# A change to a kernel

A Trainium2 kernel in raw Bass. Each change is traced through the code before it is run; then its result is given, and at the end why.

## The inputs

The reference program's inputs, by name, type and shape:

~~~text
L0_attn_x: float32 [2, 1024, 256]
L0_attn_Wq: float32 [256, 256]
L0_attn_Wk: float32 [256, 256]
L0_attn_Wv: float32 [256, 256]
L0_attn_Wo: float32 [256, 256]
L0_ffn_w_gate_up: float32 [2048, 256]
L0_ffn_w_down: float32 [256, 1024]
L1_attn_Wq: float32 [2048, 256]
L1_attn_Wk: float32 [512, 256]
L1_attn_Wv: float32 [512, 256]
L1_attn_Wo: float32 [256, 2048]
L1_attn_Wkc: float32 [32, 128]
L1_attn_Wgslc: float32 [16, 256]
L1_attn_Wgswa: float32 [16, 256]
L1_ffn_w_gate: float32 [1024, 256]
L1_ffn_w_up: float32 [1024, 256]
L1_ffn_w_down: float32 [256, 1024]
L2_attn_W_in: float32 [256, 4640]
L2_attn_b_in: float32 [4640]
L2_attn_conv_w: float32 [2560, 4]
L2_attn_conv_b: float32 [2560]
L2_attn_A_log: float32 [32]
L2_attn_D_param: float32 [32]
L2_attn_dt_bias: float32 [32]
L2_attn_norm_w: float32 [2048]
L2_attn_W_out: float32 [2048, 256]
L2_attn_b_out: float32 [256]
L2_attn_mup_vector: float32 [4640]
L2_ffn_w1: float32 [704, 256]
L2_ffn_w2: float32 [704, 256]
L2_ffn_w3: float32 [256, 704]
L3_attn_Ws: float32 [256, 32]
L3_attn_Wa: float32 [256, 32]
L3_attn_Wo: float32 [256, 256]
L3_attn_bo: float32 [256]
L3_ffn_router_w: float32 [256, 16]
L3_ffn_W1: float32 [16, 256, 512]
L3_ffn_W2: float32 [16, 512, 256]
~~~

## The kernel

This version passes the check below. Parts that the changes do not touch are left out, as marked.

~~~python
import numpy as np
from contextlib import ExitStack
import concourse.bass as bass
from concourse import mybir
F32 = mybir.dt.float32
U32 = mybir.dt.uint32
I32 = mybir.dt.int32
F32R = mybir.dt.float32r
ALU = mybir.AluOpType
ACT = mybir.ActivationFunctionType
AX = mybir.AxisListType
T = 2048
NT = 16
D = 256
NEG = -1.0e30
X0, XNT0, CONST0, WA0, WF0, WK0, EX0, END = 0, 4096, 8192, 9216, 22224, 28672, 52000, 53200
# ... lines 17 to 19 left out
class Signal:
    def __init__(self, sem, base):
        self.sem, self.base = sem, base
class Waits:
    def __init__(self, engine):
        self.engine, self.had = engine, {}
    def wait_ge(self, signal, n):
        n = n + signal.base if n > 0 else 0
        if n > self.had.get(signal.sem.name, 0):
            self.had[signal.sem.name] = n
            self.engine.wait_ge(signal.sem, n)
class Slots:
    def __init__(self, n):
        self.n, self.at, self.freed = n, -1, [None] * n
    def take(self, name, count):
        self.at = (self.at + 1) % self.n
        before, self.freed[self.at] = self.freed[self.at], (name, count)
        return self.at, before
class Order:
    def __init__(self):
        self.steps, self.count, self.no = [], {}, {}
    def add(self, *step):
        n = self.count.get(step[0], 0)
        self.count[step[0]] = n + 1
        self.no[step] = n
        self.steps.append(step)
class Tally:
    def __init__(self):
        self.n, self.at = 0, {}
    def add(self, *key):
        self.n += 1
        self.at[key] = self.n
class Net:
    def __init__(self, nc, ctx, ins, outs):
# ... lines 54 to 57 left out
        with nc.sbuf_tensor("back", [128, END - R0], F32) as self.back:
            pass
        self.rounded = ctx.enter_context(nc.sbuf_tensor("rounded", [128, END - R0], F32R))
        self.PS = ctx.enter_context(nc.psum_tensor("ps", [128, 8, 512], F32))
# ... lines 62 to 64 left out
        self.X = self.sb(X0, 16, 256)
        self.XNT = self.sb(XNT0, 2, 2048)
        self.ident = self.sb(CONST0, 128)
# ... lines 68 to 73 stand in the diff
            self.sems[name] = self.ctx.enter_context(self.nc.semaphore(name))
            self.made[name] = 0
        base = self.made[name]
        self.made[name] += total
        return Signal(self.sems[name], base)
# ... lines 79 to 91 left out
    def sb(self, at, *shape):
        if at >= R0:
            return self.view(self.back, at - R0, shape)
        return self.view(self.front, at, shape)
class Stage:
    def pe(self, e, w):
        pass
    def act(self, e, w):
        pass
    def dve(self, e, w):
        pass
    def pool(self, e, w):
        pass
    def sp(self, e, w):
        pass
class Barrier(Stage):
    def __init__(self, net):
        self.all = net.flag("all_done", 4)
    def pe(self, e, w):
        e.drain().then_inc(self.all.sem, 1)
        w.wait_ge(self.all, 4)
    def act(self, e, w):
        e.drain().then_inc(self.all.sem, 1)
        w.wait_ge(self.all, 4)
    def dve(self, e, w):
        e.drain().then_inc(self.all.sem, 1)
        w.wait_ge(self.all, 4)
    def pool(self, e, w):
        e.drain().then_inc(self.all.sem, 1)
        w.wait_ge(self.all, 4)
    def sp(self, e, w):
        w.wait_ge(self.all, 4)
class Begin(Stage):
    def __init__(self, net):
        self.net = net
        self.x = [net.flag("x_in%d" % g, 16) for g in range(4)]
        self.blank = net.flag("blank", 2)
        self.const = net.flag("consts", 2)
    def pe(self, e, w):
        w.wait_ge(self.const, 2)
    def act(self, e, w):
        w.wait_ge(self.const, 2)
    def dve(self, e, w):
        w.wait_ge(self.const, 2)
    def pool(self, e, w):
# ... lines 137 to 142 stand in the diff
        e.affine_select(out=k.ident, in_=k.ident, compare_op=ALU.not_equal, fill=1.0, base=0, pattern=[[-1, 128]],
                        channel_multiplier=1).then_inc(self.const.sem, 1)
        e.affine_select(out=k.mask, in_=k.mask, compare_op=ALU.is_ge, fill=NEG, base=0, pattern=[[-1, 128]],
                        channel_multiplier=1).then_inc(self.const.sem, 1)
        w.wait_ge(self.const, 2)
    def sp(self, e, w):
        for g in range(4):
            x = slice(4 * g, 4 * g + 4)
            e.dma_start(self.net.X[:, x, :], self.net.ins["x"][:, x, :]).then_inc(self.x[g].sem, 16)
class Load(Stage):
    def __init__(self, net, name, pairs, more=0):
        self.net, self.pairs = net, pairs
        self.total = 16 * (len(pairs) + more)
        self.arrived = net.flag(name, self.total)
    def sp(self, e, w):
# ... lines 158 to 199 stand in the diff
            e.bn_stats(self.st[:, i, :], X[:, i, :]).then_inc(self.stat.sem, 1)
# ... lines 201 to 234 stand in the diff
        self.m = net.flag("f_mul", 32)
        self.d = net.flag("f_down", 8)
        self.x = net.flag("f_added", 8)
    def pe(self, e, w):
        PS, XNT = self.net.PS, self.net.XNT
        w.wait_ge(self.load.arrived, self.load.total)
        for step in self.order.steps:
            n = self.order.no[step]
            if step[0] == "up":
# ... lines 244 to 246 left out
                for k in range(2):
                    t = e.matmul(PS[:, n % 2, :], self.Wgu[:, k, f * 128:f * 128 + 128], XNT[:, k, tok],
                                 start=(k == 0), stop=(k == 1))
                t.then_inc(self.g.sem, 1)
                w.wait_ge(self.m, n - 1)
                for k in range(2):
# ... lines 253 to 273 stand in the diff
            n = self.order.no[step]
            if step[0] == "up":
                _, tt, f = step
                w.wait_ge(self.s, n + 1)
                w.wait_ge(self.u, n + 1)
# ... lines 279 to 290 stand in the diff
        self.blank = net.flag("z_blank", 1)
        self.done = net.flag("z_done", 2)
    def dve(self, e, w):
        e.memset(self.h.KS.bitcast(F32), 0.0).then_inc(self.blank.sem, 1)
    def pool(self, e, w):
        net, h = self.net, self.h
# ... lines 297 to 302 left out
        e.drain().then_inc(self.done.sem, 1)
# ... lines 304 to 309 left out
class Heads0(Stage):
    def __init__(self, net):
        self.net = net
        sb, sbr = net.sb, net.sbr
# ... lines 314 to 317 left out
        self.Wd = sb(WA0 + 3072, 8, 256)
# ... lines 319 to 327 left out
        at = WK0
# ... lines 329 to 333 left out
        self.work = at + 19200
        self.PT = [sb(at + 19200 + 2048 * i, 4, 512) for i in range(2)]
        self.load = Load(net, "w_attn", [(self.W[0][0], "l0_wq"), (self.W[0][1], "l0_wqs"), (self.W[1][0], "l0_wk"),
                                         (self.W[1][1], "l0_wks"), (self.Wv, "l0_wv"), (self.Wo, "l0_wo"),
                                         (self.Tc, "l0_tc"), (self.Ts, "l0_ts")])
    def plan(self, net, ffn):
        self.ffn = ffn
        order = self.order = Order()
# ... lines 342 to 393 left out
        for step in order.steps:
# ... lines 395 to 449 left out
        i, before = self.slot[key]
# ... lines 451 to 467 left out
    def pe(self, e, w):
        net, PS, XNT, P = self.net, self.net.PS, self.net.XNT, self.products
        w.wait_ge(self.load.arrived, self.load.total)
        w.wait_ge(self.scaled, 2)
        for step in self.order.steps:
# ... lines 473 to 568 left out
    def act(self, e, w):
        PS, A = self.net.PS, self.activations
# ... lines 571 to 573 left out
        for step in self.order.steps:
# ... lines 575 to 620 left out
    def dve(self, e, w):
        D, X = self.results, self.net.X
        w.wait_ge(self.load.arrived, self.load.total)
        for step in self.order.steps:
# ... lines 625 to 687 left out
    def pool(self, e, w):
        G = self.pooled
        for step in self.order.steps:
# ... lines 691 to 721 left out
        for step in self.order.steps:
# ... lines 723 to 728 left out
class Heads1(Stage):
    def __init__(self, net):
        self.net = net
        sb = net.sb
# ... lines 733 to 737 left out
        self.tmp = [sb(EX0 + 512 * i, 512) for i in range(2)]
# ... lines 739 to 744 left out
        work = WK0 + 13568
# ... lines 746 to 749 left out
        self.load = Load(net, "w_attn", [(self.Wk, "l1_wk"), (self.Wv, "l1_wv"), (self.Tc, "l1_tc"), (self.Ts, "l1_ts"),
                                         (self.Wg, "l1_wg"), (self.Wq, "l1_wq")])
        self.late = Load(net, "w_attn_out", [(self.Wo, "l1_wo")])
    def plan(self, net, ffn, Wd):
        self.ffn, self.Wd = ffn, Wd
        order = self.order = Order()
# ... lines 756 to 758 left out
        def beside(G, qt):
# ... lines 760 to 770 left out
        rest, now, end = [], [], None
        for n, (G, qt) in enumerate(units):
            for h in range(4):
# ... lines 774 to 777 left out
                if h == 0:
# ... lines 779 to 781 left out
                    now, rest = now[:cut], now[cut:]
# ... lines 783 to 797 left out
        for step in order.steps:
# ... lines 799 to 857 left out
        before = self.slot[key][1]
# ... lines 859 to 871 left out
    def turned(self, step):
# ... lines 873 to 877 left out
    def pe(self, e, w):
        net, PS, XNT, P = self.net, self.net.PS, self.net.XNT, self.products
        w.wait_ge(self.load.arrived, self.load.total)
        for step in self.order.steps:
# ... lines 882 to 944 left out
    def act(self, e, w):
        PS, A = self.net.PS, self.activations
        for step in self.order.steps:
# ... lines 948 to 980 left out
    def dve(self, e, w):
        X, D = self.net.X, self.results
        for step in self.order.steps:
# ... lines 984 to 1035 left out
    def pool(self, e, w):
        S = self.pooled
        for step in self.order.steps:
            kind = step[0]
            if kind == "proj":
# ... lines 1041 to 1044 left out
                e.tensor_tensor(dst, dst, self.tmp[self.order.no[step] % 2], ALU.add).then_inc(S.sem, 1)
# ... lines 1046 to 1054 left out
    def sp(self, e, w):
        w.wait_ge(self.products, self.pn["score", 55, 3])
        e.dma_start(self.Wd, self.net.ins["l1_wd"]).then_inc(self.ffn.arrived.sem, 16)
class Clear(Stage):
    def __init__(self, net):
        self.net = net
        self.zero = net.sb(CONST0 + 784, 128)
        self.blank = net.flag("clear_blank", 1)
        self.done = net.flag("clear_done", 16)
    def pool(self, e, w):
        e.memset(self.zero, 0.0).then_inc(self.blank.sem, 1)
# ... lines 1066 to 1069 left out
class Mamba(Stage):
    def __init__(self, net):
        self.net = net
        sb, m = net.sb, net.misc
        self.Win = sb(WA0, 2, 4640)
        self.Wout = sb(WA0 + 9280, 16, 256)
# ... lines 1076 to 1081 left out
        self.vec = sb(m, 204)
        v = self.vec
        self.mup, self.bin, self.cw, self.cb, self.Dv, self.nw = (v[:, 0:36], v[:, 36:72], v[:, 72:152], v[:, 152:172],
# ... lines 1085 to 1091 stand in the diff
        self.XC = [sb(WA0 + 13376, 2, 1024), sb(WK0 + 8208, 2, 1024)]
        self.sq = [sb(WA0 + 16192 + 512 * i, 512) for i in range(2)]
        self.rs = [sb(EX0 + 1024 + 8 * i, 8) for i in range(2)]
        self.mhalf = sb(EX0 + 1048, 8)
        self.pair = net.sbr(EX0 + 1056, 64)
        self.XD = sb(WK0 + 10256, 8, 256)
        self.LT = sb(WK0 + 12304, 4, 8, 128)
        self.Y = sb(WK0 + 16400, 2, 1024)
        self.CP = sb(WK0 + 18448, 1024)
        self.R = net.sbr(WK0 + 19472, 2048)
        self.Z = [sb(WK0 + 21520 + 512 * i, 512) for i in range(2)]
# ... lines 1103 to 1110 stand in the diff
        self.read = net.flag("b_read", 1)
    def dve(self, e, w):
        m = self.mem
        w.wait_ge(m.load.arrived, m.load.total)
        e.tensor_tensor(m.bm, m.bin, m.mup, ALU.mult)
        e.drain().then_inc(self.read.sem, 1)
    def pool(self, e, w):
        net, m = self.net, self.mem
        for i in range(4):
            e.tensor_copy(m.ident4[:, i * 128:i * 128 + 128], net.ident)
        w.wait_ge(m.load.arrived, m.load.total)
        w.wait_ge(self.read, 1)
        for i in range(NT):
            e.tensor_tensor(net.X[:, i, :], net.X[:, i, :], m.bout, ALU.add)
class MambaSteps(Stage):
    def __init__(self, net, mem):
        self.net, self.m = net, mem
        s = net.flag
        self.mm = s("d_mm", 1)
        self.lin = s("d_lin", 5)
        self.exp = s("d_exp", 2)
        self.chain = s("d_chain", 24)
        self.a_in = s("d_a_in", 1)
        self.a = s("d_a", 1)
        self.turned = s("d_turned", 4)
        self.r = s("d_rows", 4)
        self.prod = s("d_products", 17)
        self.high = s("d_high", 4)
# ... lines 1139 to 1144 stand in the diff
                             start=(k == 0), stop=(k == 1))
        t.then_inc(self.mm.sem, 1)
        w.wait_ge(self.a, 1)
        W1 = net.sb(WK0 + 512, 16, 32)
        for j in range(4):
            w.wait_ge(self.r, j - 1)
            for i in range(4):
                t = e.transpose(net.PS[0:32, 2 + j % 2, i * 128:i * 128 + 128], W1[:, j * 4 + i, :], net.ident)
            t.then_inc(self.turned.sem, 1)
    def act(self, e, w):
        net, m = self.net, self.m
        W1, W2 = net.sb(WK0 + 512, 16, 32), net.sb(WK0 + 1024, 16, 32)
        w.wait_ge(self.lin, 5)
        e.activation(W2, W1, ACT.Exp).then_inc(self.exp.sem, 1)
        e.activation(m.dv[:, 3, :], m.dv[:, 3, :], ACT.Exp).then_inc(self.exp.sem, 1)
        w.wait_ge(self.a_in, 1)
        e.activation(W1, W1, ACT.Exp, scale=-1.0).then_inc(self.a.sem, 1)
        rows = net.sb(WK0 + 12304, 2048)
        w.wait_ge(self.prod, 17)
        for j in range(4):
            o = slice(j * 512, j * 512 + 512)
            e.activation(m.R[0:64, o], rows[0:64, o], ACT.Copy).then_inc(self.high.sem, 1)
    def dve(self, e, w):
        net, m = self.net, self.m
# ... lines 1169 to 1186 left out
        e.reciprocal(W[3], W[3]).then_inc(c.sem, 1)
# ... lines 1188 to 1206 left out
        for j in range(4):
            w.wait_ge(self.turned, j + 1)
            e.tensor_copy(R[0:32, j * 512:j * 512 + 512], net.PS[0:32, 2 + j % 2, :]).then_inc(self.r.sem, 1)
        w.wait_ge(self.r, 4)
        for i in range(16):
# ... lines 1212 to 1217 stand in the diff
            e.tensor_scalar(m.Wout[:, k, :], m.Wout[:, k, :], m.nw[:, k:k + 1], None, ALU.mult)
        w.wait_ge(self.prod, 17)
        for j in range(4):
            o = slice(j * 512, j * 512 + 512)
            w.wait_ge(self.high, j + 1)
            e.tensor_tensor(m.R[64:128, o], R[0:64, o], m.R[0:64, o], ALU.subtract)
    def pool(self, e, w):
        m, ident = self.m, self.net.ident
        e.memset(m.mhalf, -0.5)
        e.tensor_tensor(m.pair, ident[:, 0:64], ident[:, 64:128], ALU.add)
        e.memset(m.RAW[:, :, 0:3], 0.0)
class MambaScan(Stage):
    def __init__(self, net, mem):
        self.net, self.m = net, mem
        order = self.order = Order()
# ... lines 1233 to 1273 left out
        for step in order.steps:
# ... lines 1275 to 1328 left out
    A, B, S, Y = (0, 1), (2, 3, 4), 7, (5, 6)
# ... lines 1330 to 1336 left out
        i, before = self.slot[key]
# ... lines 1338 to 1346 left out
    def pe(self, e, w):
        net, m, P = self.net, self.m, self.products
        ident, XNT = net.ident, net.XNT
        S = net.PS[:, self.S, 0:256].rearrange("p (c d) -> p c d", c=4)
        for step in self.order.steps:
# ... lines 1352 to 1455 left out
    def act(self, e, w):
        net, m, A = self.net, self.m, self.activations
        for step in self.order.steps:
            kind = step[0]
            if kind == "raw":
# ... lines 1461 to 1465 left out
                for tt in range(2):
                    w.wait_ge(self.products, self.pn[step + (tt,)])
                    e.activation(m.RAW[:, i % 2, 3 + tt * 512:3 + tt * 512 + 512], self.bank(step + (tt,), self.A),
                                 ACT.Identity, scale=m.mup[:, tile:tile + 1],
                                 bias=m.bm[:, tile:tile + 1]).then_inc(A.sem, 1)
# ... lines 1471 to 1481 left out
            elif kind == "gate":
# ... lines 1483 to 1487 left out
                e.activation(m.Z[s], self.bank(step, self.A), ACT.Silu, scale=m.mup[:, tile:tile + 1],
                             bias=m.bm[:, tile:tile + 1]).then_inc(A.sem, 1)
# ... lines 1490 to 1499 left out
    def dve(self, e, w):
        net, m, D = self.net, self.m, self.results
        S = net.PS[:, self.S, 0:256].rearrange("p (c d) -> p c d", c=4)
        for step in self.order.steps:
            kind = step[0]
            if kind not in ("raw", "first", "tap", "bt"):
# ... lines 1506 to 1508 left out
                four = slice(c4 * 4, c4 * 4 + 4)
# ... lines 1510 to 1598 left out
        net, m, G = self.net, self.m, self.pooled
        for step in self.order.steps:
# ... lines 1601 to 1639 left out
        for step in self.order.steps:
# ... lines 1641 to 1654 left out
class Quantize(Stage):
    def __init__(self, net, mem, scan):
        self.net, self.m, self.scan = net, mem, scan
        self.XH, self.XL = net.sbr(R0, 2, 2048), net.sbr(R0 + 4096, 2, 2048)
        self.Q12 = net.sbr(R0 + 8192, 2, 1408)
        self.Q3 = net.sbr(R0 + 11008, 6, 256)
        self.st = net.sb(WA0, 8)
        self.w3 = net.flag("w_ffn3", 16)
        self.high = net.flag("q_high", 8)
        self.sum = net.flag("q_sum", 3)
        self.all = net.flag("q_all", 3)
        self.gam = net.flag("q_gamma", 3)
        self.thr = net.flag("q_half", 6)
        self.low = net.flag("q_low", 3)
    def pe(self, e, w):
        for n in range(3):
            w.wait_ge(self.sum, n + 1)
            w.wait_ge(self.gam, n - 1)
            e.matmul(self.net.PS[:, n % 2, 0:1], self.net.ones, self.st[:, n:n + 1], start=True,
                     stop=True).then_inc(self.all.sem, 1)
    def act(self, e, w):
        for i in range(8):
            tt, k = i // 2, i % 2
            tok = slice(tt * 512, tt * 512 + 512)
            e.activation(self.XH[:, k, tok], self.net.XNT[:, k, tok], ACT.Copy).then_inc(self.high.sem, 1)
    def dve(self, e, w):
        net, m, st = self.net, self.m, self.st
        w.wait_ge(self.scan.w12, 16)
# ... lines 1683 to 1698 left out
    def pool(self, e, w):
        for i in range(8):
            tt, k = i // 2, i % 2
            tok = slice(tt * 512, tt * 512 + 512)
            w.wait_ge(self.high, i + 1)
            e.tensor_tensor(self.XL[:, k, tok], self.net.XNT[:, k, tok], self.XH[:, k, tok], ALU.subtract)
# ... lines 1705 to 1723 stand in the diff
        self.d, self.x = s("t_down", 8), s("t_added", 8)
    @staticmethod
    def rows(f):
        return 64 if f == 5 else 128
    def pe(self, e, w):
        PS, q = self.net.PS, self.q
        XP = (q.XH, q.XL)
        for step in self.order.steps:
            n = self.order.no[step]
            if step[0] == "up":
# ... lines 1734 to 1740 left out
                t.then_inc(self.g.sem, 1)
                w.wait_ge(self.m, n - 1)
                for k in range(4):
# ... lines 1744 to 1763 stand in the diff
            w.wait_ge(self.m, n - 2)
            e.activation(self.tmp[n % 3][:r, :], self.net.PS[:r, n % 2, :], ACT.Sigmoid).then_inc(self.s.sem, 1)
            w.wait_ge(self.m, n + 1)
            w.wait_ge(self.d, 2 * (tt - 1))
            e.activation(self.H[tt % 2][:r, 0, f, :], self.prod[n % 3][:r, :], ACT.Copy).then_inc(self.hi.sem, 1)
    def dve(self, e, w):
        X, PS = self.net.X, self.net.PS
        for step in self.order.steps:
            n = self.order.no[step]
            if step[0] == "up":
                r = self.rows(step[2])
                w.wait_ge(self.s, n + 1)
                w.wait_ge(self.u, n + 1)
# ... lines 1777 to 1790 stand in the diff
            w.wait_ge(self.d, 2 * (tt - 1))
            e.tensor_tensor(self.H[tt % 2][:r, 1, f, :], self.prod[n % 3][:r, :], self.H[tt % 2][:r, 0, f, :],
                            ALU.subtract).then_inc(self.lo.sem, 1)
class Memory3:
    def __init__(self, net):
        sb = net.sb
# ... lines 1797 to 1799 left out
        self.bo = sb(P0 + 640, 256)
        self.Wr = sb(P0 + 896, 2, 16)
        self.XN = sb(P0 + 1024, 16, 256)
        self.QT, self.KT = sb(P0 + 5120, 1024), sb(P0 + 6144, 1024)
        self.AW = P0 + 7168
        self.MW = MW = self.AW + 3584
# ... lines 1806 to 1810 left out
        self.load = Load(net, "w_attn", [(self.Wsa, "l3_wsa"), (self.Wo, "l3_wo"), (self.bo, "l3_bo"),
                                         (self.Wr, "l3_wr")])
    def row(self, n, i):
        return bass.IndirectOffsetOnAxis(ap=self.idx[:, n, i:i + 1].bitcast(U32), axis=0)
class LoadExperts(Stage):
    def __init__(self, net, first, last, signal=None):
        self.net, self.first, self.last = net, first, last
        self.arrived = signal or net.flag("w_experts", 32 * 16)
        self.after = None
    def sp(self, e, w):
        if self.after:
            w.wait_ge(*self.after)
        for x in range(self.first, self.last):
            at = EW0 + 2048 * x if x < 14 else XNT0 + 2048 * (x - 14)
            e.dma_start(self.net.sbw(at, 2, 512), self.net.ins["l3_w1"][:, x]).then_inc(self.arrived.sem, 16)
            e.dma_start(self.net.sbw(at + 1024, 4, 256), self.net.ins["l3_w2"][:, x]).then_inc(self.arrived.sem, 16)
# ... lines 1827 to 1841 stand in the diff
        MW, sb = mem.MW, net.sb
        self.tables = [sb(MW + 256 * i, 16, 16) for i in range(6)]
        self.base = sb(MW + 1536, 17, 16)
        self.M8, self.I8 = sb(MW + 1808, 16, 8), sb(MW + 1936, 16, 8)
        self.IF = sb(MW + 2064, 16, 2)
        self.io, self.io128, self.io47 = sb(MW + 2096, 16), sb(MW + 2112, 16), sb(MW + 2128, SLOTS)
# ... lines 1848 to 1869 left out
    def pe(self, e, w):
        net, m = self.net, self.m
        PS = net.PS
        w.wait_ge(m.load.arrived, m.load.total)
# ... lines 1874 to 1878 left out
        for tt in range(4):
# ... lines 1880 to 1888 left out
    def act(self, e, w):
        m, PS = self.m, self.net.PS
        for tt in range(4):
            r = slice(32 * (tt // 2), 32 * (tt // 2) + 32)
            kb = slice((tt % 2) * 512, (tt % 2) * 512 + 512)
            w.wait_ge(self.qk, tt + 1)
            e.activation(m.QT[r, kb], PS[0:32, tt, :], ACT.Copy)
            e.activation(m.KT[r, kb], PS[32:64, tt, :], ACT.Copy,
                         scale=float(np.float32(1.0 / np.sqrt(32)))).then_inc(self.qkd.sem, 1)
        w.wait_ge(self.gap, 1)
        e.activation(m.PR[:, :, 1], m.PR[:, :, 1], ACT.Exp).then_inc(self.gexp.sem, 1)
    def dve(self, e, w):
        net, m, c = self.net, self.m, self.chain
        PS = net.PS
# ... lines 1903 to 1937 left out
        e.tensor_tensor(self.st0, self.inc, self.ne, ALU.subtract).then_inc(c.sem, 1)
# ... lines 1939 to 1948 left out
        e.tensor_reduce(self.fidx[:, 1, :], O2, AX.X, ALU.add).then_inc(self.found.sem, 1)
# ... lines 1950 to 1955 left out
        e.tensor_reduce(self.ft, self.big, AX.X, ALU.add).then_inc(k.sem, 1)
# ... lines 1957 to 1969 left out
        e.reciprocal(m.PR[:, :, 0], m.PR[:, :, 0]).then_inc(k.sem, 1)
        w.wait_ge(k, 8)
        e.tensor_tensor(m.PR[:, :, 1], m.PR[:, :, 1], m.PR[:, :, 0], ALU.mult).then_inc(self.shares.sem, 1)
    def pool(self, e, w):
        m = self.m
        for dst, step, n in ((self.io, 1, 16), (self.io128, 128, 16), (self.io47, 1, SLOTS)):
# ... lines 1976 to 1982 left out
        w.wait_ge(self.clear.done, 16)
        for i in range(NT):
# ... lines 1985 to 1992 stand in the diff
            order.add("score", qt)
            for s in ready:
                order.add(*s)
            ready = [("turn", qt, j) for j in range(min(2, qt + 1))]
# ... lines 1997 to 2021 left out
    def pe(self, e, w):
        net, m, PS = self.net, self.m, self.net.PS
        r = slice(32 * self.b, 32 * self.b + 32)
        w.wait_ge(self.router.qkd, 4)
        for step in self.order.steps:
# ... lines 2027 to 2060 left out
    def act(self, e, w):
        PS = self.net.PS
        for step in self.order.steps:
            kind, qt = step[:2]
            n = self.order.no[step]
            if kind == "score":
# ... lines 2067 to 2069 left out
                if qt > 1:
                    w.wait_ge(self.tu, self.order.no["turn", qt - 2, qt - 2] + 1)
# ... lines 2072 to 2074 left out
            elif kind == "turn" and n % 2 == 0:
                w.wait_ge(self.tu, n + 1)
                w.wait_ge(self.mu, n - 3)
                e.activation(self.PT[n % 4], PS[:, 4 + n % 3, 0:128], ACT.Copy).then_inc(self.eva.sem, 1)
            elif kind == "tail":
                w.wait_ge(self.n2, qt + 1)
                e.activation(self.nb[qt % 2][:, 256:512], PS[:, 7, 0:256], ACT.Copy).then_inc(self.nc.sem, 1)
    def dve(self, e, w):
        net, m, PS, X = self.net, self.m, self.net.PS, self.net.X
        for step in self.order.steps:
# ... lines 2085 to 2087 left out
            if kind == "score":
# ... lines 2089 to 2092 left out
                if qt > 1:
                    w.wait_ge(self.tu, self.order.no["turn", qt - 2, qt - 2] + 1)
                e.tensor_reduce(st[:, 0, 0:1], s[:, :nk], AX.X, ALU.max, negate=True).then_inc(self.mx.sem, 1)
# ... lines 2096 to 2099 left out
            elif kind == "tail":
                nb = self.nb[qt % 2]
                w.wait_ge(self.ex, qt + 1)
                e.reciprocal(st[:, 2, 0:1], st[:, 1, 0:1]).then_inc(self.rc.sem, 1)
                w.wait_ge(self.rc, qt + 1)
                w.wait_ge(self.mu, self.order.no["mul", qt, qt] + 1)
                w.wait_ge(self.nw, qt - 1)
# ... lines 2107 to 2112 stand in the diff
                    w.wait_ge(self.router.shares, 1)
                    w.wait_ge(self.got[qt - 4], 128)
                    w.wait_ge(self.nx, qt + 1)
                    for i in range(4 * qt - 16, 4 * qt - 12):
                        e.scalar_tensor_tensor(X[:, i, :], m.YT[:, 0, i, :], m.PR[:, i, 0:1], X[:, i, :], ALU.mult,
# ... lines 2118 to 2121 left out
    def pool(self, e, w):
        m = self.m
        if self.b == 1:
            for i in range(NT):
                for n in range(2):
                    e.indirect_dma_start(m.YT[:, n, i, :], None, self.net.yg,
                                         m.row(n, i)).then_inc(self.got[i // 4].sem, 16)
class Experts(Stage):
    def __init__(self, net, mem, router, weights):
        self.net, self.m, self.router, self.weights = net, mem, router, weights
        at = mem.MW
# ... lines 2133 to 2140 left out
        self.xp, self.xt, self.up, self.si = s("e_x_turned", SLOTS), s("e_xt", SLOTS), s("e_up", SLOTS), s("e_silu", SLOTS)
        self.hp, self.ht, self.dn, self.yc = s("e_h_turned", SLOTS), s("e_ht", SLOTS), s("e_down", SLOTS), s("e_y", SLOTS)
    def pe(self, e, w):
        net, m, PS = self.net, self.m, self.net.PS
        whole = net.whole
        col = {}
        w.wait_ge(self.router.cols, 1)
        w.wait_ge(self.weights.arrived, 32 * 16)
# ... lines 2149 to 2182 left out
    def act(self, e, w):
        PS = self.net.PS
        for n in range(-1, SLOTS + 1):
# ... lines 2186 to 2191 left out
            if s >= 0:
                w.wait_ge(self.dn, s + 1)
                w.wait_ge(self.out[s % 3], 16 * (s // 3))
                e.activation(self.Yb[s % 3], PS[:, 6 + s % 2, 0:256], ACT.Copy).then_inc(self.yc.sem, 1)
    def dve(self, e, w):
        PS = self.net.PS
        for n in range(-2, SLOTS):
            s = n + 2
            if s < SLOTS:
                w.wait_ge(self.xp, s + 1)
                w.wait_ge(self.up, s - 2)
# ... lines 2203 to 2208 left out
    def sp(self, e, w):
        xg, yg = self.net.xg, self.net.yg
        w.wait_ge(self.router.sent, 32 * 16)
# ... lines 2212 to 2222 left out
class Stored(Stage):
    def __init__(self, net, experts):
        self.x = experts
    def pool(self, e, w):
        for i in range(3):
            w.wait_ge(self.x.out[i], 16 * len(range(i, SLOTS, 3)))
class End(Stage):
    def __init__(self, net):
        self.net = net
        self.out = net.flag("out", 16)
    def sp(self, e, w):
        e.dma_start(self.net.outs["out"], self.net.X).then_inc(self.out.sem, 16)
        w.wait_ge(self.out, 16)
def stages(net):
    start = Begin(net)
    out = [start]
    h = Heads0(net)
    Wgu, Wd = net.sb(WF0, 2, 2048), net.sb(WF0 + 4096, 8, 256)
    f = Load(net, "w_ffn", [(Wgu, "l0_wgu")], 1)
# ... lines 2242 to 2269 stand in the diff
        net = Net(nc, ctx, ins, outs)
        block = ctx.enter_context(nc.Block())
# ... lines 2272 to 2300 left out
def rope(n, d):
    inv = (np.float32(1.0) / np.power(np.float32(10000.0), np.arange(d // 2, dtype=np.float32) / np.float32(d // 2)))
    ang = np.arange(n, dtype=np.float32)[:, None] * inv.astype(np.float32)[None, :]
    return np.cos(ang).T.astype(np.float32), np.sin(ang).T.astype(np.float32)
def layout(i):
# ... lines 2306 to 2308 left out
    turned = (h + np.concatenate([np.arange(8, 16), np.arange(8)])[None]).ravel()
# ... lines 2310 to 2351 left out
def kernel(**inputs):
# ... lines 2353 to 2357 left out
    ins = {k: nc.dram_tensor(k, v.shape, mybir.dt.from_np(v.dtype), kind="ExternalInput").ap()
           for k, v in arrays.items()}
    outs = {"out": nc.dram_tensor("out", (128, 16, 256), F32, kind="ExternalOutput").ap()}
# ... lines 2361 to 2363 left out
~~~

## The check

Each version is built for the chip and then run in the instruction-level simulator with its race detector on. The run must end, and the outputs must be finite and agree with the reference within bounds. A version can fail by a data race, a semaphore race, a deadlock, NaN or inf, wrong values, a read of memory that it has not written, or a refusal by the build. The simulator fills memory that was never written with NaN and refuses most reads of bytes that still belong to an earlier tile.

## Change 1, to the kernel above

~~~diff
--- before.py
+++ after.py
@@ -68,6 +68,7 @@
         self.mask = self.sb(CONST0 + 128, 128)
         self.ones = self.sb(CONST0 + 256, 128)
         self.eps = self.sb(CONST0 + 384, 1)
+        self.mhalf = self.sb(CONST0 + 388, 4)
         self.misc = CONST0 + 400
     def flag(self, name, total):
         if name not in self.sems:
@@ -137,6 +138,7 @@
         k = self.net
         e.memset(k.ones, 1.0)
         e.memset(k.eps, 1e-5)
+        e.memset(k.mhalf, -0.5)
         e.memset(k.ident, 0.0).then_inc(self.blank.sem, 1)
         e.memset(k.mask, 0.0).then_inc(self.blank.sem, 1)
         w.wait_ge(self.blank, 2)
@@ -158,42 +160,43 @@
         for dst, src in self.pairs:
             e.dma_start(dst, self.net.ins[src]).then_inc(self.arrived.sem, 16)
 class Norm(Stage):
-    def __init__(self, net, XN=None, work=WK0, x=None):
-        self.net, self.XN, self.x = net, XN, x
+    def __init__(self, net, XN=None, work=WK0, x=None, inside=False):
+        self.net, self.XN, self.x, self.inside = net, XN, x, inside
         self.st = net.sb(work, 16, 6)
         self.mv = net.sb(work + 96, 16, 2)
         self.sd = net.sb(work + 128, 16)
         self.tmp = [net.sb(work + 256 + 256 * i, 256) for i in range(8)]
         self.stat = net.flag("n_stat", 16)
         self.mean = net.flag("n_mean", 16)
+        self.add = net.flag("n_eps", 4 if inside else 0)
         self.root = net.flag("n_root", 4)
-        self.inv = net.flag("n_inv", 4)
+        self.inv = net.flag("n_inv", 0 if inside else 4)
         self.xn = net.flag("n_xn", 16)
         self.turned = net.flag("n_turned", 16)
         self.out = net.flag("n_out", 4)
     def row(self, i):
         return self.tmp[i % 8] if self.XN is None else self.XN[:, i, :]
-    def pe(self, e, w):
-        for i in range(NT):
+    def banks(self, g):
+        at = 6 if self.inside else 2 * g
+        return self.net.PS[:, at:at + 2, :]
+    def pe_turn(self, e, w, g):
+        if self.inside:
+            w.wait_ge(self.out, g)
+        for i in range(4 * g, 4 * g + 4):
             w.wait_ge(self.xn, i + 1)
             for c in range(2):
-                o = self.net.PS[:, 2 * (i // 4) + c, (i % 4) * 128:(i % 4) * 128 + 128]
-                t = e.transpose(o, self.row(i)[:, c * 128:c * 128 + 128], self.net.ident)
+                t = e.transpose(self.banks(g)[:, c, (i % 4) * 128:(i % 4) * 128 + 128],
+                                self.row(i)[:, c * 128:c * 128 + 128], self.net.ident)
             t.then_inc(self.turned.sem, 1)
     def act_root(self, e, w, g):
         w.wait_ge(self.mean, 4 * g + 4)
         e.activation(self.sd[:, 4 * g:4 * g + 4], self.mv[:, 4 * g:4 * g + 4, 1], ACT.Sqrt,
                      bias=self.net.eps).then_inc(self.root.sem, 1)
-    def act(self, e, w):
-        self.act_root(e, w, 0)
-        for g in range(4):
-            if g < 3:
-                self.act_root(e, w, g + 1)
-            w.wait_ge(self.turned, 4 * g + 4)
-            e.activation(self.net.XNT[:, :, g * 512:g * 512 + 512], self.net.PS[:, 2 * g:2 * g + 2, :],
-                         ACT.Copy).then_inc(self.out.sem, 1)
+    def act_out(self, e, w, g):
+        w.wait_ge(self.turned, 4 * g + 4)
+        e.activation(self.net.XNT[:, :, g * 512:g * 512 + 512], self.banks(g), ACT.Copy).then_inc(self.out.sem, 1)
     def dve_stats(self, e, w, g):
-        X = self.net.X
+        X, four = self.net.X, slice(4 * g, 4 * g + 4)
         if self.x:
             w.wait_ge(self.x[g], 16)
         for i in range(4 * g, 4 * g + 4):
@@ -201,34 +204,57 @@
         for i in range(4 * g, 4 * g + 4):
             w.wait_ge(self.stat, i + 1)
             e.bn_aggr(self.mv[:, i, :], self.st[:, i, :]).then_inc(self.mean.sem, 1)
+        if self.inside:
+            w.wait_ge(self.mean, 4 * g + 4)
+            e.tensor_scalar(self.sd[:, four], self.mv[:, four, 1], 1e-5, None, ALU.add).then_inc(self.add.sem, 1)
+    def dve_rows(self, e, w, g):
+        sd = self.sd[:, 4 * g:4 * g + 4]
+        w.wait_ge(self.root, g + 1)
+        if not self.inside:
+            e.reciprocal(sd, sd).then_inc(self.inv.sem, 1)
+            w.wait_ge(self.inv, g + 1)
+        w.wait_ge(self.mean, 4 * g + 4)
+        for i in range(4 * g, 4 * g + 4):
+            if self.XN is None:
+                w.wait_ge(self.turned, i - 7)
+            e.tensor_scalar(self.row(i), self.net.X[:, i, :], self.mv[:, i, 0:1], self.sd[:, i:i + 1],
+                            ALU.subtract, ALU.mult).then_inc(self.xn.sem, 1)
+    def pool_root(self, e, w, g):
+        sd = self.sd[:, 4 * g:4 * g + 4]
+        w.wait_ge(self.add, g + 1)
+        e.tensor_tensor(sd, sd, self.net.mhalf, ALU.pow).then_inc(self.root.sem, 1)
+    def pe(self, e, w):
+        for g in range(4):
+            self.pe_turn(e, w, g)
+    def act(self, e, w):
+        self.act_root(e, w, 0)
+        for g in range(4):
+            if g < 3:
+                self.act_root(e, w, g + 1)
+            self.act_out(e, w, g)
     def dve(self, e, w):
         self.dve_stats(e, w, 0)
         for g in range(4):
             if g < 3:
                 self.dve_stats(e, w, g + 1)
-            sd = self.sd[:, 4 * g:4 * g + 4]
-            w.wait_ge(self.root, g + 1)
-            e.reciprocal(sd, sd).then_inc(self.inv.sem, 1)
-            w.wait_ge(self.inv, g + 1)
-            w.wait_ge(self.mean, 4 * g + 4)
-            for i in range(4 * g, 4 * g + 4):
-                if self.XN is None:
-                    w.wait_ge(self.turned, i - 7)
-                e.tensor_scalar(self.row(i), self.net.X[:, i, :], self.mv[:, i, 0:1], self.sd[:, i:i + 1],
-                                ALU.subtract, ALU.mult).then_inc(self.xn.sem, 1)
+            self.dve_rows(e, w, g)
 class Ffn(Stage):
-    def __init__(self, net, Wgu, Wd, load, work=WK0):
-        self.net, self.Wgu, self.Wd, self.load = net, Wgu, Wd, load
+    def __init__(self, net, Wgu, Wd, load, norm, work=WK0):
+        self.net, self.Wgu, self.Wd, self.load, self.norm = net, Wgu, Wd, load, norm
         self.tmp = [net.sb(work + 512 * i, 512) for i in range(3)]
         self.H = [net.sb(work + 1536 + 4096 * i, 8, 512) for i in range(2)]
         self.order = Order()
         for tt in range(5):
-            if tt < 4:
-                for f in range(8):
-                    self.order.add("up", tt, f)
-            if tt > 0:
-                for i in (0, 2):
-                    self.order.add("down", tt - 1, i)
+            rest = [[("down", tt - 1, 0), ("down", tt - 1, 2), ("stats", tt - 1)], [("rows", tt - 1)],
+                    [("turn", tt - 1)], [("out", tt - 1)]] if tt else [[]] * 4
+            for f in range(8 if tt < 4 else 0):
+                self.order.add("up", tt, f)
+                if f in (2, 4, 5, 6):
+                    for s in rest.pop(0):
+                        self.order.add(*s)
+            for r in rest:
+                for s in r:
+                    self.order.add(*s)
         self.g = net.flag("f_gate", 32)
         self.u = net.flag("f_up", 32)
         self.s = net.flag("f_silu", 32)
@@ -253,21 +279,27 @@
                     t = e.matmul(PS[:, 2 + n % 2, :], self.Wgu[:, k, 1024 + f * 128:1024 + f * 128 + 128],
                                  XNT[:, k, tok], start=(k == 0), stop=(k == 1))
                 t.then_inc(self.u.sem, 1)
-            else:
+            elif step[0] == "turn":
+                self.norm.pe_turn(e, w, step[1])
+            elif step[0] == "down":
                 _, tt, i = step
                 w.wait_ge(self.m, 8 * tt + 8)
-                w.wait_ge(self.x, n - 3)
+                w.wait_ge(self.x, n - 1)
                 for j in range(2):
                     for k in range(8):
-                        t = e.matmul(PS[:, 4 + n % 4, j * 256:j * 256 + 256],
+                        t = e.matmul(PS[:, 4 + n % 2, j * 256:j * 256 + 256],
                                      self.H[tt % 2][:, k, (i + j) * 128:(i + j) * 128 + 128], self.Wd[:, k, :],
                                      start=(k == 0), stop=(k == 7))
                 t.then_inc(self.d.sem, 1)
     def act(self, e, w):
-        for n in range(32):
-            w.wait_ge(self.g, n + 1)
-            w.wait_ge(self.m, n - 2)
-            e.activation(self.tmp[n % 3], self.net.PS[:, n % 2, :], ACT.Silu).then_inc(self.s.sem, 1)
+        for step in self.order.steps:
+            n = self.order.no[step]
+            if step[0] == "up":
+                w.wait_ge(self.g, n + 1)
+                w.wait_ge(self.m, n - 2)
+                e.activation(self.tmp[n % 3], self.net.PS[:, n % 2, :], ACT.Silu).then_inc(self.s.sem, 1)
+            elif step[0] == "out":
+                self.norm.act_out(e, w, step[1])
     def dve(self, e, w):
         X, PS = self.net.X, self.net.PS
         for step in self.order.steps:
@@ -279,12 +311,20 @@
                 w.wait_ge(self.d, 2 * (tt - 1))
                 e.tensor_tensor(self.H[tt % 2][:, f, :], self.tmp[n % 3], PS[:, 2 + n % 2, :],
                                 ALU.mult).then_inc(self.m.sem, 1)
-            else:
+            elif step[0] == "stats":
+                w.wait_ge(self.x, 2 * step[1] + 2)
+                self.norm.dve_stats(e, w, step[1])
+            elif step[0] == "rows":
+                self.norm.dve_rows(e, w, step[1])
+            elif step[0] == "down":
                 _, tt, i = step
                 x = X[:, tt * 4 + i:tt * 4 + i + 2, :]
                 w.wait_ge(self.d, n + 1)
-                e.tensor_tensor(x, x, PS[:, 4 + n % 4, :].rearrange("p (a b) -> p a b", a=2),
+                e.tensor_tensor(x, x, PS[:, 4 + n % 2, :].rearrange("p (a b) -> p a b", a=2),
                                 ALU.add).then_inc(self.x.sem, 1)
+    def pool(self, e, w):
+        for g in range(4):
+            self.norm.pool_root(e, w, g)
 class Zeros0(Stage):
     def __init__(self, net, heads):
         self.net, self.h = net, heads
@@ -1085,7 +1125,7 @@
                                                                   v[:, 172:188], v[:, 188:204])
         self.bm = sb(m + 204, 36)
         self.dv = sb(m + 240, 4, 32)
-        self.bout = sb(WK0 + 20000, 256)
+        self.bout = sb(WK0 + 21520, 256)
         self.BC = sb(WK0, 4, 1024)
         self.BT = sb(WK0 + 4096, 8, 256)
         self.RAW = sb(WK0 + 6144, 2, 1032)
@@ -1103,8 +1143,9 @@
         self.Bd = sb(WK0 + 22544, 4, 4, 32)
         self.H = [sb(WK0 + 23056 + 64 * i, 64) for i in range(4)]
         self.ach = sb(m + 368, 8)
-        self.load = Load(net, "w_attn", [(self.Win, "l2_win"), (self.Wout, "l2_wout"), (self.vec, "l2_vec"),
+        self.load = Load(net, "w_attn", [(self.Win, "l2_win"), (self.vec, "l2_vec"),
                                          (self.dv, "l2_dt"), (self.bout, "l2_bout")])
+        self.late = Load(net, "w_attn_out", [(self.Wout, "l2_wout")])
 class MambaBias(Stage):
     def __init__(self, net, mem):
         self.net, self.mem = net, mem
@@ -1139,6 +1180,7 @@
     def pe(self, e, w):
         net, m = self.net, self.m
         p = net.PS[:, 0, :]
+        w.wait_ge(m.load.arrived, m.load.total)
         for i in range(NT):
             for k in range(2):
                 t = e.matmul(p[:, i * 32:i * 32 + 32], net.XNT[:, k, i * 128:i * 128 + 128], m.Win[:, k, 4608:4640],
@@ -1212,6 +1254,7 @@
             o = slice(i * 128, i * 128 + 128)
             e.tensor_tensor_scan(R[32:64, o], R[0:32, o], net.ones[0:32, :], 1.0, ALU.mult,
                                  ALU.mult).then_inc(self.prod.sem, 1)
+        w.wait_ge(m.late.arrived, 16)
         w.wait_ge(self.prod, 16)
         e.memset(R[0:32, 0:2048:128], 0.0).then_inc(self.prod.sem, 1)
         for k in range(16):
@@ -1705,19 +1748,23 @@
     def sp(self, e, w):
         e.dma_start(self.m.W3, self.net.ins["l2_w3"]).then_inc(self.w3.sem, 16)
 class Ternary(Stage):
-    def __init__(self, net, q, work=WA0):
-        self.net, self.q = net, q
+    def __init__(self, net, q, norm, work):
+        self.net, self.q, self.norm = net, q, norm
         self.tmp = [net.sb(work + 512 * i, 512) for i in range(3)]
         self.prod = [net.sb(work + 1536 + 512 * i, 512) for i in range(3)]
         self.H = [net.sbr(R0 + 12544 + 6144 * i, 2, 6, 512) for i in range(2)]
         self.order = Order()
         for tt in range(5):
-            if tt < 4:
-                for f in range(6):
-                    self.order.add("up", tt, f)
-            if tt > 0:
-                for i in (0, 2):
-                    self.order.add("down", tt - 1, i)
+            rest = [[("down", tt - 1, 0), ("down", tt - 1, 2), ("stats", tt - 1)], [("rows", tt - 1)],
+                    [("turn", tt - 1)], [("out", tt - 1)]] if tt else [[]] * 4
+            for f in range(6 if tt < 4 else 0):
+                self.order.add("up", tt, f)
+                if f in (2, 3, 4, 5):
+                    for s in rest.pop(0):
+                        self.order.add(*s)
+            for r in rest:
+                for s in r:
+                    self.order.add(*s)
         s = net.flag
         self.g, self.u, self.s, self.m = s("t_gate", 24), s("t_up", 24), s("t_sig", 24), s("t_mul", 24)
         self.hi, self.lo = s("t_high", 24), s("t_low", 24)
@@ -1744,20 +1791,27 @@
                     t = e.matmul(PS[:r, 2 + n % 2, :], q.Q12[:, k // 2, 704 + f * 128:704 + f * 128 + r],
                                  XP[k % 2][:, k // 2, tok], start=(k == 0), stop=(k == 3))
                 t.then_inc(self.u.sem, 1)
-            else:
+            elif step[0] == "turn":
+                self.norm.pe_turn(e, w, step[1])
+            elif step[0] == "down":
                 _, tt, i = step
                 w.wait_ge(self.hi, 6 * tt + 6)
                 w.wait_ge(self.lo, 6 * tt + 6)
-                w.wait_ge(self.x, n - 3)
+                w.wait_ge(self.x, n - 1)
                 for j in range(2):
                     for k in range(12):
                         r = self.rows(k // 2)
-                        t = e.matmul(PS[:, 4 + n % 4, j * 256:j * 256 + 256],
+                        t = e.matmul(PS[:, 4 + n % 2, j * 256:j * 256 + 256],
                                      self.H[tt % 2][:r, k % 2, k // 2, (i + j) * 128:(i + j) * 128 + 128],
                                      q.Q3[:r, k // 2, :], start=(k == 0), stop=(k == 11))
                 t.then_inc(self.d.sem, 1)
     def act(self, e, w):
-        for n in range(24):
+        for step in self.order.steps:
+            if step[0] == "out":
+                self.norm.act_out(e, w, step[1])
+            if step[0] != "up":
+                continue
+            n = self.order.no[step]
             tt, f = n // 6, n % 6
             r = self.rows(f)
             w.wait_ge(self.g, n + 1)
@@ -1777,14 +1831,24 @@
                 w.wait_ge(self.lo, n - 2)
                 e.tensor_tensor(self.prod[n % 3][:r, :], self.tmp[n % 3][:r, :], PS[:r, 2 + n % 2, :],
                                 ALU.mult).then_inc(self.m.sem, 1)
-            else:
+            elif step[0] == "stats":
+                w.wait_ge(self.x, 2 * step[1] + 2)
+                self.norm.dve_stats(e, w, step[1])
+            elif step[0] == "rows":
+                self.norm.dve_rows(e, w, step[1])
+            elif step[0] == "down":
                 _, tt, i = step
                 x = X[:, tt * 4 + i:tt * 4 + i + 2, :]
                 w.wait_ge(self.d, n + 1)
-                e.tensor_tensor(x, x, PS[:, 4 + n % 4, :].rearrange("p (a b) -> p a b", a=2),
+                e.tensor_tensor(x, x, PS[:, 4 + n % 2, :].rearrange("p (a b) -> p a b", a=2),
                                 ALU.add).then_inc(self.x.sem, 1)
     def pool(self, e, w):
-        for n in range(24):
+        for step in self.order.steps:
+            if step[0] == "stats":
+                self.norm.pool_root(e, w, step[1])
+            if step[0] != "up":
+                continue
+            n = self.order.no[step]
             tt, f = n // 6, n % 6
             r = self.rows(f)
             w.wait_ge(self.hi, n + 1)
@@ -1827,15 +1891,12 @@
 class Bias3(Stage):
     def __init__(self, net, mem):
         self.net, self.m = net, mem
-        self.read = net.flag("b_read", 1)
-    def dve(self, e, w):
-        e.drain().then_inc(self.read.sem, 1)
+        self.added = net.flag("b_added", 16)
     def pool(self, e, w):
         X = self.net.X
         w.wait_ge(self.m.load.arrived, self.m.load.total)
-        w.wait_ge(self.read, 1)
         for i in range(NT):
-            e.tensor_tensor(X[:, i, :], X[:, i, :], self.m.bo, ALU.add)
+            e.tensor_tensor(X[:, i, :], X[:, i, :], self.m.bo, ALU.add).then_inc(self.added.sem, 1)
 class Router(Stage):
     def __init__(self, net, mem, clear):
         self.net, self.m, self.clear = net, mem, clear
@@ -1985,8 +2046,8 @@
             for n in range(2):
                 e.indirect_dma_start(self.net.xg, m.row(n, i), m.XN[:, i, :], None).then_inc(self.sent.sem, 16)
 class Attend3(Stage):
-    def __init__(self, net, mem, router, b):
-        self.net, self.m, self.router, self.b = net, mem, router, b
+    def __init__(self, net, mem, router, b, bias):
+        self.net, self.m, self.router, self.b, self.bias = net, mem, router, b, bias
         order = self.order = Order()
         ready = []
         for qt in range(8):
@@ -2107,6 +2168,7 @@
                 e.tensor_scalar(nb[:, 0:256], PS[:, 7, 0:256], st[:, 2, 0:1], None,
                                 ALU.mult).then_inc(self.nn.sem, 1)
                 x = X[:, self.b * 8 + qt, :]
+                w.wait_ge(self.bias.added, 16)
                 w.wait_ge(self.nw, qt + 1)
                 e.tensor_tensor(x, x, PS[:, 7, 0:256], ALU.add).then_inc(self.nx.sem, 1)
                 if self.b == 1 and qt >= 4:
@@ -2242,28 +2304,32 @@
     out += [h.load, f, Zeros0(net, h), Norm(net, work=h.work, x=start.x), Barrier(net)]
     h.plan(net, f)
     out += [h, Barrier(net)]
-    ffn = Ffn(net, Wgu, h.Wd, f)
+    beside = WK0 + 9728
+    ffn = Ffn(net, Wgu, h.Wd, f, Norm(net, work=beside, inside=True))
     h = Heads1(net)
     out += [h.load, ffn, Barrier(net)]
     clear = Clear(net)
     f = Load(net, "w_ffn", [(Wgu, "l1_wgu")], 1)
-    out += [h.late, f, clear, Norm(net), Barrier(net)]
+    out += [h.late, f, clear]
     h.plan(net, f, Wd)
-    out += [h, Barrier(net), Ffn(net, Wgu, Wd, f), Barrier(net)]
+    out += [h, Barrier(net)]
     m = Mamba(net)
-    out += [m.load, Norm(net), MambaBias(net, m), Barrier(net), MambaSteps(net, m), Barrier(net)]
+    out += [m.load, Ffn(net, Wgu, Wd, f, Norm(net, work=beside, inside=True)), Barrier(net)]
+    out += [m.late, MambaBias(net, m), MambaSteps(net, m), Barrier(net)]
     scan = MambaScan(net, m)
     q = Quantize(net, m, scan)
-    out += [scan, Barrier(net), q, Barrier(net), Ternary(net, q), Barrier(net)]
+    out += [scan, Barrier(net), q, Barrier(net)]
     m = Memory3(net)
     weights = LoadExperts(net, 0, 14)
-    out += [m.load, weights, Norm(net, m.XN, m.AW), Bias3(net, m), Barrier(net)]
+    out += [m.load, Ternary(net, q, Norm(net, m.XN, m.AW, inside=True), m.MW), Barrier(net)]
+    bias = Bias3(net, m)
+    out += [weights, bias]
     router = Router(net, m, clear)
     late = LoadExperts(net, 14, 16, weights.arrived)
     late.after = (router.qk, 4)
     x = Experts(net, m, router, weights)
-    out += [router, late, Attend3(net, m, router, 0), Barrier(net), x, Stored(net, x), Barrier(net),
-            Attend3(net, m, router, 1), Barrier(net), End(net)]
+    out += [router, late, Attend3(net, m, router, 0, bias), Barrier(net), x, Stored(net, x), Barrier(net),
+            Attend3(net, m, router, 1, bias), Barrier(net), End(net)]
     return out
 def build(nc, ins, outs):
     with ExitStack() as ctx:
~~~

### Trace

1. Hunks in order.
- Net: new `mhalf` at CONST0+388, 4 words; Begin's Pool memsets it to -0.5.
- Norm: split into per-group parts; `inside` uses PSUM banks 6-7, new flag `n_eps`, Pool `pow` instead of Sqrt and reciprocal.
- Ffn: order gains stats/rows/turn/out; down uses banks 4-5 with `self.x, n - 1`; new `pool`.
- Mamba: `bout` moves to WK0+21520; `Wout` moves to a `late` load on `w_attn_out`.
- MambaSteps: PE waits on `m.load`; DVE waits on `m.late.arrived, 16`.
- Ternary: same interleave; `work` becomes `m.MW`.
- Bias3: `b_read` wait removed, `b_added` added; Attend3 waits for 16.
- stages: three Norm stages and their barriers folded into Ffn/Ternary; loads move earlier.

2. `mhalf` covers CONST0+388..392, between `eps` (384) and `misc` (400). It is written in Begin and first read after two Barriers, each of which drains Pool. `tensor_tensor(sd, sd, mhalf, ALU.pow)` has shapes [128,4], all in SBUF, which Pool can reach. The Trainium skill does not say whether Pool supports `pow`; `m.mhalf` in Mamba suggests a similar use in omitted lines. Left open.

3. Flag bases. `n_eps` total is 0 for the first Norm and 4 inside; `n_inv` the reverse. Inside, `dve_stats` increments `add` 4 times, `pool_root` increments `root` 4 times, `inv` never. The totals match the increments, so bases stay right.

4. Ffn order. tt=0: `[[]] * 4` is an outer list of four, popped at f=2,4,5,6. tt=1: up f0-2, down(0,0), down(0,2), stats0, up f3-4, rows0, up f5, turn0, up f6, out0, up f7. tt=4: only the rest. Deadlock? Down n=0 waits m≥8, met by tt=0. The DVE mul for tt=2, f0 waits d≥2, issued in tt=1. Stats0 waits x≥2, both earlier on DVE. Rows0 waits root≥1 from Pool, which waits add≥1. Turn g waits out≥g, one tt earlier. Rows2, i=8, waits turned≥1, done in tt=1. Every wait points backwards in the shared order, so no cycle forms.

5. PSUM. Down n writes bank 4+n%2; its previous reader is the DVE add n-2, which makes x=n-1: n=2 waits x≥1, n=7 waits x≥6. Correct. Banks 6-7: turn g+1 waits `self.out, g+1`, act_out waits turned≥4g+4. Both directions are closed.

6. Does `act_out` overwrite XNT under the up matmuls? Out g writes tokens g*512.., read by up(g,·). Chain: out g waits turned 4g+4, incremented by PE transposes issued after up(g,·); matmuls complete in program order per the Trainium skill's PSUM page. Up(g+1) reads other tokens. In Ternary the matmuls read XH/XL instead.

7. `sd`: DVE writes `sd[:, four]` after `mean≥4g+4`, Pool waits add, rows wait root. Rows read X after stats waited x≥2g+2. Norm work `beside` = WK0+9728: Ffn's H ends at 1536+8192=9728; Norm runs to 9728+256+2048=12032, that is 40704. No overlap with Ffn's own buffers.

8. First Ffn stage, `[h.load, ffn]`. The Heads1 load already ran beside this Ffn; only WK0+9728..12032 is newly live. Heads1's addresses are left out (its `work` starts at WK0+13568). The next stage loses its barrier, but `h.late`, `f`, `clear` touch weights and the zero tile; `Heads1.sp` comes after `f` on SP. Whether Heads1 waits for `late.arrived` is left out; the removed Barrier never waited on a DMA count, so such a wait must already exist.

9. Second Ffn stage, `[m.load, Ffn]`. Win: WA0=9216..18496. Wgu at WF0=22224..26320, Wd 26320..28368. Wout 18496..22592 overlaps Wgu, hence the late load after the Barrier. `vec` and `dv` land at misc: 8592..8796 and 8832..8960; `clear.zero` is CONST0+784=8976, clear of them. `bout` = 28672+21520=50192..50448, beyond Norm's 40704.

10. Does `bout` collide later? It aliases `Z[0]`, written only in MambaScan, a Barrier after MambaBias. The old place WK0+20000 lies inside `R` (WK0+19472..21520), now written in the same stage; the new place begins exactly at its end. Closed.

11. Stage `[m.late, MambaBias, MambaSteps]`, formerly split by a Barrier. The Barrier gave, through DVE and Pool waits, arrival of `m.load`. PE now waits itself; DVE runs MambaBias first with `wait_ge(m.load.arrived, ...)`; ACT reads `dv` after `lin≥5` from DVE. Pool neighbours: MambaBias copies `ident4` and adds `bout` into X; MambaSteps' Pool writes `m.mhalf` (53048), `pair` (53056..53120), RAW; disjoint from X and `bout`. `bm` is followed by a DVE drain. The address of `ident4` and DVE lines 1169-1206 are left out. XNT comes from the inside Norm before the Barrier, and X was read there before the bias add. `w_attn_out` base: 16 from Heads1, so the wait is 32, met only once this DMA completes provided Heads1's finished. `Wout` scaling follows that wait.

12. Ternary stage. Buffers: `tmp`, `prod` at MW..MW+3072; Norm at AW..AW+2304, below MW=AW+3584; XN at P0+1024..5120; loads at P0..P0+928. P0 and R0 are left out. Live beside them: XH/XL/Q12/Q3 at R0..R0+12544, H to R0+24832, so R0≤28368. Formerly Ternary used WA0..WA0+3072. If P0=WA0, AW=16384, MW=19968, end 23040; R0 must be at least that. Expert weights, 14×2048=28672 words from EW0, fit below 53200 only if EW0≤24528, and they were loaded beside XN and AW. This is consistent with a low P0 region under R0, but the sum cannot be formed.

13. Ternary order: pops at f=2,3,4,5. Down n=0 waits hi≥6, lo≥6. Pool: stats0 comes after up(1,2)'s low, waiting add≥1. DVE up(1,3) waits lo≥n-2=7, from Pool's up(1,0), earlier. ACT up(1,f) waits d≥0; up(2,0) d≥2, earlier on PE. Rows0 follows up(1,3) and needs only root≥1. No cycle. With XN set, rows need no `turned` wait. Whether old XNT is read in Ternary: its last reader is Quantize, a Barrier earlier.

14. Last merged stage `[weights, bias, router, late, Attend3]`. Expert DMAs follow the Barrier ending Ternary's H use. They formerly ran beside `m.load` and continued into this stage, so their region is free. Bias3 writes X on Pool after `m.load` arrives; Norm's X reads ended at the Barrier, which replaces `b_read`. Attend3's `x + PS[:, 7]` waits added≥16, covering all rows. For b=1 the same wait is already met. Pool runs Bias3 before Router's iotas, so no cycle arises. `late` writes XNT after `router.qk, 4`, unchanged. Router's DVE reads in omitted lines: Wr arrival was implied by the old Barrier; PE waits `m.load` itself. `w_attn` DMAs from different stages share a semaphore, but each earlier total was waited on before its Barrier.

15. Weighing. No printed line shows a fault. The riskiest new accesses are the XNT overwrite and the shared banks 6-7, closed by `w.wait_ge(self.turned, 4 * g + 4)` and `w.wait_ge(self.out, g)`, and Attend3's X add, closed by `self.bias.added, 16`. Open points: XNT write-after-read order by transitivity, Pool `pow`, and unseen addresses (P0, Heads1 weights, `ident4`), where an overlap would give a data race. The forecast is a pass.

Verdict before the run: it passes the check (chance of passing: 66 in 100).

### Result

The version passed the check. It also gave the right result on a Trainium2 chip.

## Why change 1 passed

A near version failed with a data race:

~~~text
RaceCondition: Single-core race (core 0)
WRITE(rounded) without proper synchronization with prior op READ(back) which is Pool instruction #502, but this WRITE is only synchronized with Pool instructions through #482.
Prior Instruction I-24904 :  PL TensorTensor out=[dt.float32@front_set+3840:[[28368, 128], [1, 256]]] in=[dt.float32@front_set+3840:[[28368, 128], [1, 256]], dt.float32@back_set+20304:[[24832, 128], [1, 256]]] op=AluOpType.add 
Current Instruction I-15734 : ACT Activation out=[dt.float32r@rounded_set+20288:[[24832, 64], [1, 512]]] in=[dt.float32@back_set+13120:[[24832, 64], [1, 512]], 0, 1, 0] func=ActivationFunctionType.Copy  update:S[d_high]++1
~~~

From that version to this one:

~~~diff
--- before.py
+++ after.py
@@ -1126,5 +1126,5 @@
         self.bm = sb(m + 204, 36)
         self.dv = sb(m + 240, 4, 32)
-        self.bout = sb(WK0 + 20000, 256)
+        self.bout = sb(WK0 + 21520, 256)
         self.BC = sb(WK0, 4, 1024)
         self.BT = sb(WK0 + 4096, 8, 256)
~~~

The weak place is the stage `[m.late, MambaBias(net, m), MambaSteps(net, m), Barrier(net)]`. A `Barrier(net)` used to separate the two classes, and that made it safe for `bout` to lie inside `R`. Now Pool's adds `e.tensor_tensor(net.X[:, i, :], net.X[:, i, :], m.bout, ALU.add)` increment nothing, and no printed wait puts ACT's copies into `m.R[0:64, o]` after them. The Trainium skill, "Trainium Architecture — The Big Picture", states the rule: engines run in parallel and synchronize only through semaphores.

The line that keeps it right is `self.bout = sb(WK0 + 21520, 256)`. `R` spans WK0+19472 to WK0+21520, so `bout` starts where `R` ends. It shares words with `Z[0]`, whose printed write is in `MambaScan`, behind a Barrier.

The near version kept WK0+20000. The message's row width 28368 is R0, so `bout` is 48672−28368 = 20304, the `back` offset that I-24904 reads. Its X offset 3840 = 15×256 matches the last add. `R` starts at 19776, so I-15734's offset 20288 is the copy for j=1. It covers 20288 to 20800 and contains `bout` (20304 to 20560). ACT is synchronized only through Pool #482, and the gap to #502 is likely the four `ident4` copies and sixteen adds. The new offset is 21824 = 19776+2048.

The trace in hindsight. Step 10 decided it: it placed the old `bout` inside `R` (WK0+19472 to 21520), now written in the same stage, and the new one at its end. Step 15 left this access out of its ranking of risks.



Steps 2, 8, 11, 12 and 14 rested on left-out lines, as did step 10's "written only in MambaScan". Step 12's "If P0=WA0" was a guess; the message fixes R0 at 28368, that step's upper bound. The build and the chip result show that Pool `pow` works here. The race detector flagged neither the XNT overwrite nor the unseen addresses.

To carry over. When a barrier between two raw Bass stages is removed, compare the address range (in PSUM, the banks) of every buffer one stage reads or writes with every buffer the other writes (in PSUM, also reads), including views under another tensor name. Each overlap between two engines needs a semaphore chain or a new address.
